# A change to a kernel

A Trainium2 kernel in raw Bass. Each change is traced through the code before it is run; then its result is given, and at the end why.

## The inputs

The reference program's inputs, by name, type and shape:

~~~text
L0_attn_x: float32 [1, 4096, 256]
L0_attn_Wq: float32 [256, 256]
L0_attn_bq: float32 [256]
L0_attn_Wk: float32 [2, 256, 256]
L0_attn_bk: float32 [2, 256]
L0_attn_Wv: float32 [2, 256, 256]
L0_attn_bv: float32 [2, 256]
L0_attn_Wo: float32 [256, 256]
L0_attn_bo: float32 [256]
L0_attn_ln_g: float32 [256]
L0_attn_ln_b: float32 [256]
L0_ffn_gate_w: float32 [256, 8]
L0_ffn_bias: float32 [8]
L0_ffn_up_w: float32 [8, 256, 1024]
L0_ffn_up_b: float32 [8, 1024]
L0_ffn_down_w: float32 [8, 1024, 256]
L0_ffn_down_b: float32 [8, 256]
L0_ffn_sw_up: float32 [256, 1024]
L0_ffn_sb_up: float32 [1024]
L0_ffn_sw_down: float32 [1024, 256]
L0_ffn_sb_down: float32 [256]
L0_c: float32 [1, 256]
L0_wmod: float32 [256, 1536]
~~~

## The kernel

This version passes the check below. Parts that the changes do not touch are left out, as marked.

~~~python
from contextlib import ExitStack
import concourse.bass as bass
from concourse import mybir
ALU = mybir.AluOpType
ACT = mybir.ActivationFunctionType
F32 = mybir.dt.float32
F32R = mybir.dt.float32r
BF16 = mybir.dt.bfloat16
U32 = mybir.dt.uint32
I32 = mybir.dt.int32
AX = mybir.AxisListType
P = 128
N, C = 4096, 256
NT = N // P
# ... lines 15 to 19 left out
E, TOPK = 8, 2
INNER = 4 * C
MK = INNER // P
TR = 2 * P
# ... lines 24 to 29 stand in the diff
SLOT = 4 * CK * INNER
EPS_LN, EPS = 1e-5, 1e-6
HALF = 512
SRAW = 229312 - 2 * CK * INNER * 4
class Map:
    def __init__(self, nc, start):
        self.nc, self.at = nc, start
# ... lines 37 to 44 left out
def adaln_block(nc, x, Wq, bq, Wk, bk, Wv, bv, Wo, bo, ln_g, ln_b, gate_w, gate_b, up_w, up_b,
# ... lines 46 to 48 left out
    sem = lambda name: ctx.enter_context(nc.semaphore(name))
    sx = nc.dram_tensor("shared_part", (N, 2 * C), F32, kind="Internal").ap()
    sx_half = sx.rearrange("n (a c) -> (n a) c", c=C)
# ... lines 52 to 55 left out
    waited = sem("waited")
    def wait(eng, semaphore, value):
        eng.wait_ge(semaphore, value)
        if not isinstance(value, int):
            eng.sem_inc(waited, 1)
# ... lines 61 to 74 left out
    keep = Map(nc, -(-nc.sbuf_base // 64) * 64)
# ... lines 76 to 78 left out
    X = keep("X", [P, NT, C], F32)
# ... lines 80 to 84 left out
    gate_fb = keep("gate_fb", [P, C], F32)
# ... lines 86 to 89 left out
    rowf = keep("rowf", [P, ETL], F32)
    nomf = keep("nomf", [P, ETL], F32)
    run = keep("run", [P, E], F32)
    expo = keep("expo", [P, 2, 128], F32)
    iota_e = keep("iota_e", [P, E], F32)
    reg_e = keep("reg_e", [P, E], F32)
    etab = keep("etab", [P, ETL], I32)
    ktab = keep("ktab", [P, ETL], I32)
# ... lines 98 to 103 stand in the diff
    su = att("su", [P, 2, CK, INNER], F32R)
    sd = att("sd", [P, 2, MK, C], F32R)
    wo_at = att.at
    wo = att("wo", [P, 2, CK, C], F32R)
# ... lines 108 to 154 left out
    b2 = Map(nc, after_q)
# ... lines 156 to 194 left out
    later = lambda g, n: not isinstance(g, int) or g >= n
# ... lines 196 to 200 left out
    with ExitStack() as mem, nc.Block() as block:
# ... lines 202 to 239 left out
        def _(pool):
            step = [0]
            def link(ins):
                step[0] += 1
                ins.then_inc(pool0, 1)
                pool.wait_ge(pool0, step[0])
# ... lines 246 to 256 left out
            for k in range(CK):
                ins = nc.gpsimd.affine_select(out=eye2[:, k], in_=eye2[:, k], compare_op=ALU.not_equal, fill=1.0,
# ... lines 259 to 319 left out
            def split(n):
                a, k, h = n // 4, n // 2 % 2, n % 2
                at = slice(h * INNER // 2, (h + 1) * INNER // 2)
                src = sraw[:, a, k, at]
# ... lines 324 to 337 left out
        def _(act):
# ... lines 339 to 342 left out
            def normal(g, t):
# ... lines 344 to 348 left out
                nc.scalar.activation(xn[:, g % XR, t, 0:C], X[:, n], ACT.Identity, bias=rs1[:, 3, n:n + 1],
                                     scale=rs1[:, 1, n:n + 1]).then_inc(xn_ok, 1)
            def high(g, k):
                act.wait_ge(tp1, 2 * g + k + 1)
                nc.scalar.copy(hT[:, g % 2, 0, k], psT[:, k]).then_inc(hi1, 1)
# ... lines 354 to 392 left out
            def scale_values():
                for i in range(KV):
                    act.wait_ge(v_eye, i + 1)
                    for k in range(CK):
                        nc.scalar.activation(wv[:, k, i * C:(i + 1) * C], wA[:, 3 + i, k], ACT.Copy,
                                             scale=s_col[:, k:k + 1]).then_inc(v_done, 1)
# ... lines 399 to 631 left out
        def _(dve):
# ... lines 633 to 665 left out
            def low(g, k):
                dve.wait_ge(hi1, 2 * g + k + 1)
                nc.vector.tensor_tensor(hT[:, g % 2, 1, k], psT[:, k], f32(hT[:, g % 2, 0, k]), ALU.subtract
                                        ).then_inc(lo1, 1)
# ... lines 670 to 686 left out
            def body(g, more):
# ... lines 688 to 697 left out
                def link(ins):
                    n[0] += 1
                    ins.then_inc(k_inv, 1)
                    dve.wait_ge(k_inv, INVERSE * g + n[0])
# ... lines 702 to 790 left out
    pf = b2("pf", [P, TG, TOPK], F32)
    post = b2("post", [P, 2, TG, TOPK], U32)
    dn = b2("dn", [P, 2, TG], F32)
# ... lines 794 to 799 stand in the diff
    upto = b2("upto", [P, E, E], F32)
    tsel = b2("tsel", [P, E, E], F32)
    tend = b2("tend", [P, E], F32)
# ... lines 803 to 806 left out
    gecm = tb("gecm", [P, ETL, E], F32)
    gej = tb("gej", [P, ETL, E], F32)
    tcmp = gej[:].rearrange("p j e -> p (j e)")[:, 0:E * NT // 2].rearrange("p (e t) -> p e t", e=E)
    tabf = b2("tabf", [P, 4, ETL], F32)
# ... lines 811 to 815 left out
    raw_up = raw("raw_up", [P, CK, INNER], F32)
    raw_dn = raw("raw_dn", [P, MK, C], F32)
    W = CK * INNER
    slot0, slot1 = Map(nc, q_at), Map(nc, phase)
    wup = [m(f"wup{i}", [P, 2, CK, INNER], F32R) for i, m in enumerate((slot0, slot1))]
    wdn = [m(f"wdn{i}", [P, 2, MK, C], F32R) for i, m in enumerate((slot0, slot1))]
    assert b2.at <= SRAW, (b2.at, SRAW)
    tb_c, tb_d, tb_pool, tab_ok, pad_st, db_in, up_in, dn_in, w_hi, w_ok = [sem(n) for n in (
        "tb_c", "tb_d", "tb_pool", "tab_ok", "pad_st", "db_in", "up_in", "dn_in", "w_hi", "w_ok")]
    bx = Map(nc, x_at)
    gx = bx("gx", [P, 2, 2, 2 * C], F32)
    fin = bx("fin", [P, 2, 2, C], F32)
    bs = bx("bs", [P, 2, C], F32)
    sm = bx("sm", [P, 2, C], F32)
    hin = bx("hin", [P, 2, 2, C], F32)
    meta = bx("meta", [P, 2, 2, META], F32)
    assert bx.at <= x_at + NT * C * 4
    h_in = [sem(f"h_in{i}") for i in range(2)]
    m_in = [sem(f"m_in{i}") for i in range(2)]
    def entry(eng, table, j, most):
        return eng.value_load(table[0:1, bass.ds(j, 1)], min_val=0, max_val=most)
    def load_rows(sp, row, u):
        sp.dma_start(hin[:, u], hs[bass.ds(row, TR), 0:C].rearrange("(h p) c -> p h c", p=P)).then_inc(h_in[u], 16)
    def load_tails(sp, row, u):
        sp.dma_start(meta[:, u], hs[bass.ds(row, TR), C:ROW].rearrange("(h p) c -> p h c", p=P)).then_inc(m_in[u], 16)
# ... lines 841 to 845 left out
    def split_hi(act, n, s, which=(0, 1)):
        for i in which:
            wait(act, (up_in, dn_in)[i], 16 * n + 16)
            src = (raw_up, raw_dn)[i][:].rearrange("p k n -> p (k n)")
            dst = (wup, wdn)[i][s][:, 0].rearrange("p k n -> p (k n)")
            for h in range(2):
                at = slice(h * W // 2, (h + 1) * W // 2)
                nc.scalar.copy(dst[:, at], src[:, at]).then_inc(w_hi, 1)
    def split_lo(dve, n, s, which=(0, 1)):
        for i in which:
            src = (raw_up, raw_dn)[i][:].rearrange("p k n -> p (k n)")
            hi, lo = [(wup, wdn)[i][s][:, a].rearrange("p k n -> p (k n)") for a in range(2)]
            for h in range(2):
                at = slice(h * W // 2, (h + 1) * W // 2)
                dve.wait_ge(w_hi, 4 * n + 2 * i + h + 1)
                ins = nc.vector.tensor_tensor(lo[:, at], src[:, at], f32(hi[:, at]), ALU.subtract)
            ins.then_inc(w_ok, 1)
# ... lines 863 to 879 left out
    with ExitStack() as mem, nc.Block() as block:
# ... lines 881 to 887 left out
        def _(pe):
            def body(g, q, att_on, ffn_on):
# ... lines 890 to 954 left out
                def rank():
                    pe.wait_ge(rt_oh, f + 1)
                    nc.tensor.matmul(psM[:, RANK:RANK + TG * E], tri[:], ohb[:].rearrange("p t e -> p (t e)"),
                                     start=True, stop=False, skip_group_check=True)
                    for t in range(TG - 1):
                        n = TG - 1 - t
                        nc.tensor.matmul(psM[:, RANK + (t + 1) * E:RANK + TG * E].rearrange("p (t e) -> p t e", e=E),
                                         one_b[:], ohb[:, t:t + 1].broadcast_to([P, n, E]), start=False,
                                         stop=(t == TG - 2), skip_group_check=True)
                    for t in range(TG):
                        mm = nc.tensor.matmul(psM[:, TOTAL:TOTAL + E], one_b[:], ohb[:, t], start=(t == 0),
                                              stop=(t == TG - 1))
                    mm.then_inc(rt_mm, 1)
                def up(m):
                    if later(f, 1) or m >= 2:
                        pe.wait_ge(u_g, MK * f + m - 1)
                    if m == 0:
                        pe.wait_ge(th_lo, 2 * f + 2)
                    n = 0
                    for k in range(CK):
                        for a, b in PASSES:
                            mm = nc.tensor.matmul(psU[:, m % 2], su[:, b, k, m * P:(m + 1) * P], h2T[:, r, a, k],
                                                  start=(n == 0), stop=(n == 5))
                            n += 1
                    mm.then_inc(u_mm, 1)
                def down(m):
                    pe.wait_ge(u_lo, MK * f + m + 1)
                    if m == 0 and later(f, 1):
                        pe.wait_ge(sh_ev, 2 * f)
                    for t in range(TG):
                        for n, (a, b) in enumerate(PASSES):
                            lhs = (ghi, glo)[a][:, m % 3, t * P:(t + 1) * P]
                            mm = nc.tensor.matmul(psY[:, t // 2, (t % 2) * C:(t % 2 + 1) * C], lhs, sd[:, b, m],
                                                  start=(m == 0 and t % 2 == 0 and n == 0),
                                                  stop=(m == MK - 1 and n == 2), skip_group_check=True)
                    mm.then_inc(d_mm, 1)
                def chunk(m):
                    if ffn_on:
                        if m < MK:
                            up(m)
                        if m >= 2:
                            down(m - 2)
# ... lines 997 to 1003 left out
                if att_on:
                    outs(1)
                chunk(1)
                if isinstance(g, int) and g == 0:
                    norms(3)
# ... lines 1009 to 1018 stand in the diff
                    turn_z(0)
                    turn_z(1)
                if ffn_on:
                    down(2)
                if att_on:
# ... lines 1024 to 1043 left out
        def _(act):
            def body(g, q, att_on, ffn_on):
                f, r = g - 1, 1 - q
                def high(mm, out, dst, k):
                    act.wait_ge(mm, 2 * g + k + 1)
                    nc.scalar.copy(dst[:, 0, k], psZ[:, k]).then_inc(out, 1)
# ... lines 1050 to 1058 left out
                def score():
                    act.wait_ge(gt_ev, f + 1)
                    nc.scalar.activation(sc[:], lg[:], ACT.Sigmoid).then_inc(gt_sc, 1)
                if not att_on:
# ... lines 1063 to 1069 stand in the diff
                    gelu(1)
                    score()
                    gelu(2)
                    gelu(3)
                if att_on:
# ... lines 1075 to 1079 left out
                if att_on and not (isinstance(g, int) and g == NG - 1):
                    g2 = g + 1
                    act.wait_ge(o_mm, 2 * g2)
                    src = qT[:, :, bass.ds(HALF * g2, HALF)]
                    nc.scalar.activation(q5[:], src, ACT.Identity, bias=expo[:, 0, 0:1]).then_inc(q_pre, 1)
# ... lines 1085 to 1094 left out
        def _(dve):
            def body(g, q, att_on, ffn_on):
# ... lines 1097 to 1106 left out
                first = isinstance(g, int) and g == 0
# ... lines 1108 to 1159 left out
                def low_g(m):
                    if ffn_on:
                        dve.wait_ge(u_hi, MK * f + m + 1)
                        nc.vector.tensor_tensor(glo[:, m % 3], gf[:, m % 2], f32(ghi[:, m % 3]), ALU.subtract
                                                ).then_inc(u_lo, 1)
                ROUTE = 20
                n = [0]
                def step(ins):
                    n[0] += 1
                    ins.then_inc(rt_dve, 1)
# ... lines 1170 to 1179 left out
                def best():
                    wait(dve, gt_sc, f + 1)
                    for t in range(TG):
                        step(nc.vector.max(mx[:, t], sc[:, t]))
# ... lines 1184 to 1194 stand in the diff
                    step(nc.vector.scalar_tensor_tensor(wt[:], mx[:, :, 0:TOPK], 0.1,
                                                        dn[:, 1].unsqueeze(2).broadcast_to([P, TG, TOPK]),
                                                        ALU.mult, ALU.mult))
                    if isinstance(f, int) and f == 0:
                        dve.wait_ge(h2_set, 1)
                    for k in range(TOPK):
                        last = nc.vector.tensor_tensor(wd[:, k], oh[:, k], wt[:, :, k:k + 1].broadcast_to([P, TG, E]),
# ... lines 1202 to 1206 left out
                def place():
# ... lines 1208 to 1212 left out
                    for k in range(TOPK):
                        nc.vector.tensor_tensor(rk2[:], rk[:], oh[:, k], ALU.mult).then_inc(pf_ok, 1)
                        dve.wait_ge(pf_ok, 2 * TOPK * f + 2 * k + 1)
                        nc.vector.tensor_reduce(pf[:, :, k], rk2[:], AX.X, ALU.add).then_inc(pf_ok, 1)
                        dve.wait_ge(pf_ok, 2 * TOPK * f + 2 * k + 2)
# ... lines 1218 to 1221 left out
                def shared_read(f):
                    dve.wait_ge(d_mm, MK * f + MK)
                    if later(f, 1):
                        dve.wait_ge(sh_st, 16 * f)
                    for h in range(2):
                        nc.vector.scalar_tensor_tensor(sh[:, 2 * h:2 * h + 2],
                                                       psY[:, h].rearrange("p (t c) -> p t c", c=C), 0.1,
                                                       sbd_row[:].unsqueeze(1).broadcast_to([P, 2, C]),
# ... lines 1230 to 1254 stand in the diff
                    gate_copy()
                out_stats(0)
                if ffn_on:
                    gate_read()
                    if later(f, 1):
# ... lines 1260 to 1292 left out
            def chain(ins):
                nn[0] += 1
                ins.then_inc(rq_ok, 1)
                dve.wait_ge(rq_ok, nn[0])
            tn = [0]
            def link(ins):
                tn[0] += 1
                ins.then_inc(tb_d, 1)
                dve.wait_ge(tb_d, tn[0])
            per_tile = lambda a: a.unsqueeze(1).broadcast_to([P, ETL, a.shape[-1]])
            def table_experts():
                dve.wait_ge(tb_c, 1)
                link(nc.vector.tensor_tensor(tcmp, run[:].unsqueeze(2).broadcast_to([P, E, NT // 2]), io_k[:], ALU.is_gt))
                link(nc.vector.tensor_reduce(ntl[:], tcmp, AX.X, ALU.add))
                link(nc.vector.tensor_tensor(tsel[:], upto[:], ntl[:].unsqueeze(1).broadcast_to([P, E, E]), ALU.mult))
                link(nc.vector.tensor_reduce(tend[:], tsel[:], AX.X, ALU.add))
                link(nc.vector.tensor_tensor(gecm[:], io_t[:].unsqueeze(2).broadcast_to([P, ETL, E]), per_tile(tend[:]),
                                             ALU.is_ge))
# ... lines 1311 to 1317 stand in the diff
                                             tend[:].unsqueeze(1).broadcast_to([P, E, E]), ALU.is_ge))
# ... lines 1319 to 1324 stand in the diff
                link(nc.vector.tensor_scalar(pari[:], ktab[:], 1, None, ALU.bitwise_and))
# ... lines 1326 to 1332 stand in the diff
                link(nc.vector.tensor_reduce(tabf[:, 2], gej[:, :, 0:E - 1], AX.X, ALU.add))
                link(nc.vector.scalar_tensor_tensor(nomf[:], io_t[:], float(TR), tabf[:, 2], ALU.mult, ALU.add))
# ... lines 1335 to 1349 stand in the diff
            pf_ok = sem("pf_ok")
            staggered(dve, body)
        @block.gpsimd
        def _(pool):
            def body(g, q, att_on, ffn_on):
# ... lines 1355 to 1364 left out
                def scatter():
# ... lines 1366 to 1368 left out
                    for t in range(TG):
                        for k in range(TOPK):
                            nc.gpsimd.indirect_dma_start(
                                out=hs[:, :], out_offset=bass.IndirectOffsetOnAxis(ap=post[:, r, t, k:k + 1], axis=0),
                                in_=h2[:, r, t], in_offset=None).then_inc(scat, 16)
# ... lines 1374 to 1384 left out
            def link(ins):
                n[0] += 1
                ins.then_inc(tb_pool, 1)
                wait(pool, tb_pool, n[0])
            link(nc.gpsimd.iota(io_t[:], [[1, ETL]], base=0, channel_multiplier=0,
# ... lines 1390 to 1395 stand in the diff
            link(nc.gpsimd.memset(prow[:], 0.0))
# ... lines 1397 to 1402 stand in the diff
            for e in range(E):
                sp.dma_start(hs[e * REG:e * REG + TR, :].rearrange("(h p) c -> p h c", p=P),
                             prow[:].unsqueeze(1).broadcast_to([P, 2, ROW])).then_inc(pad_st, 16)
            for g in range(NG):
                sp.dma_start(zero_v[:, TG * g:TG * g + TG, :], prow[:, 0:C].unsqueeze(1).broadcast_to([P, TG, C])
                             ).then_inc(zero_st, 16)
            for f in range(NG - 1):
                sp.wait_ge(sh_ev, 2 * f + 2)
                sp.dma_start(shd_v[:, bass.ds(TG * f, TG), :], sh[:]).then_inc(sh_st, 16)
                sp.wait_ge(x_ev, 2 * f + 2)
                sp.dma_start(xr_v[:, bass.ds(TG * f, TG), :], X[:, bass.ds(TG * f, TG), :]).then_inc(x_st, 16)
            sp.wait_ge(x_ev, 2 * NG)
            sp.dma_start(xr_v[:, TG * (NG - 1):NT, :], X[:, TG * (NG - 1):NT, :]).then_inc(x_st, 16)
            sp.wait_ge(tab_ok, 1)
            weights(sp, entry(sp, etab, 0, E - 1))
            sp.wait_ge(zero_st, 16 * NG)
            sp.wait_ge(x_st, 16 * NG)
            sp.wait_ge(scat, 16 * TG * TOPK * NG)
# ... lines 1421 to 1427 stand in the diff
    gu = b3("gu", [P, 2, 2, TR], F32)
    gTh = b3("gTh", [P, 2, MK, TR], F32R)
    gTl = b3("gTl", [P, 2, MK, TR], F32R)
    yc = b3("yc", [P, 2, C], F32)
    ys = b3("ys", [P, 2, 2, C], F32)
    top = b3("top", [P, 2, 2], F32)
    iota_h = b3("iota_h", [P, 2], F32)
    own = b3("own", [P, 2], F32)
    sec = b3("sec", [P, 2], F32)
    widx = b3("widx", [P, 2, 2], U32)
# ... lines 1438 to 1446 stand in the diff
    MC = MK // 2
    def tiles(eng, body, last=None):
        for j in range(4):
            body(j, j % 2, True, j // 2)
# ... lines 1451 to 1455 left out
        with ExitStack() as nest:
# ... lines 1457 to 1462 left out
            if last is not None:
                last(ET)
    def needed(eng, j):
        return eng.If_ne(eng.to_reg(entry(eng, stab, j, 2)), 2)
# ... lines 1467 to 1473 stand in the diff
        psE = mem.enter_context(nc.psum_tensor("psE", [P, 2, HALF], F32))
        @block.sync
        def _(sp):
# ... lines 1477 to 1481 left out
            def ahead(j):
                e = entry(sp, ntab, j, E - 1)
                k = entry(sp, ktab, j, E)
                with sp.If_ne(sp.to_reg(e), 0):
                    wait(sp, w_ok, 2 * k + 2)
                    weights(sp, e)
            def tails(j, u):
                row = entry(sp, rtab, j, E * REG - TR)
                if later(j, 2):
                    wait(sp, y_ok, 2 * j - 2)
                    wait(sp, s_ok, 2 * j - 2)
                load_tails(sp, row, u)
            def body(j, u, more, i):
                if isinstance(j, int) and j >= FULL:
# ... lines 1496 to 1505 stand in the diff
        @block.tensor
        def _(pe):
            def turn_h(j, u, i):
                pe.wait_ge(h_in[u], 16 * i + 16)
                if later(j, 1):
                    pe.wait_ge(ht_lo, j)
# ... lines 1512 to 1516 left out
            def up(j, u):
# ... lines 1518 to 1522 left out
                for s in range(2):
                    with pe.If_eq(pe.to_reg(slot), s):
                        pe.wait_ge(w_ok, 2 * k_exp + 1)
                        pe.wait_ge(ht_lo, j + 1)
                        for c in range(MC):
                            free(2 * c + 1)
                            for m in (2 * c, 2 * c + 1):
                                n = 0
                                for k in range(CK):
                                    for a, b in PASSES:
                                        mm = nc.tensor.matmul(psU[:, c, (m % 2) * TR:(m % 2 + 1) * TR],
                                                              wup[s][:, a, k, m * P:(m + 1) * P], eT[:, u, b, k],
# ... lines 1535 to 1541 stand in the diff
                    with pe.If_eq(pe.to_reg(slot), s):
                        if more:
                            turn_h(j + 2, u, i + 1)
                        pe.wait_ge(w_ok, 2 * k_exp + 2)
                        if later(j, 2):
# ... lines 1547 to 1567 stand in the diff
            def ahead(j, new, which):
                with act.If_ne(act.to_reg(new), 0):
# ... lines 1570 to 1576 stand in the diff
            def high(j, u):
                act.wait_ge(ht_mm, j + 1)
                nc.scalar.copy(eT[:, u, 0].rearrange("p k n -> p (k n)"), psH[:]).then_inc(ht_hi, 1)
            def chunk(j, u, e, c):
                wait(act, eu_mm, MC * j + c + 1)
                if later(j, 1) or c >= 2:
                    wait(act, eu_lo, MC * j + c - 1)
                for m in range(2):
                    nc.scalar.activation(gu[:, c % 2, m], psU[:, c, m * TR:(m + 1) * TR], ACT.Gelu,
                                         bias=ubias[:, bass.ds(e * MK + 2 * c + m, 1)]).then_inc(eu_g, 1)
                act.wait_ge(eu_g, MK * j + 2 * c + 2)
                if later(j, 2):
                    act.wait_ge(ey_mm, j - 1)
                nc.scalar.copy(gTh[:, u, 2 * c:2 * c + 2], gu[:, c % 2]).then_inc(eu_hi, 1)
# ... lines 1591 to 1595 left out
            def part_out(j, u, i, e):
                wait(act, ey_ev, j + 1)
                if later(j, 2):
                    wait(act, w_st[u], 32 * i)
                for h in range(2):
# ... lines 1601 to 1623 stand in the diff
        def _(dve):
            def ahead(j, new, which):
                with dve.If_ne(dve.to_reg(new), 0):
                    k = entry(dve, ktab, j, E)
                    slot = entry(dve, stab, j, 2)
                    for s in range(2):
                        with dve.If_eq(dve.to_reg(slot), 1 - s):
                            split_lo(dve, k + 1, s, which)
            def low(j, u):
                dve.wait_ge(ht_hi, j + 1)
                nc.vector.tensor_tensor(eT[:, u, 1].rearrange("p k n -> p (k n)"), psH[:],
                                        f32(eT[:, u, 0].rearrange("p k n -> p (k n)")), ALU.subtract).then_inc(ht_lo, 1)
            def low_g(j, u, c):
                dve.wait_ge(eu_hi, MC * j + c + 1)
                nc.vector.tensor_tensor(gTl[:, u, 2 * c:2 * c + 2], gu[:, c % 2],
                                        f32(gTh[:, u, 2 * c:2 * c + 2]), ALU.subtract).then_inc(eu_lo, 1)
            def targets(j, u, i):
                wait(dve, m_in[u], 16 * i + 16)
                if later(j, 2):
                    wait(dve, w_st[u], 32 * i)
                    wait(dve, o_st[u], 32 * i)
                tok, half, hi = [meta[:, u, :, n:n + 1].rearrange("p h a -> p (h a)") for n in (E + 1, E + 2, E + 3)]
                nc.vector.scalar_tensor_tensor(own[:], hi, nomf[:, bass.ds(j, 1)], hi, ALU.is_ge, ALU.mult).then_inc(ix_c, 1)
                wait(dve, ix_c, 2 * j + 1)
                nc.vector.scalar_tensor_tensor(sec[:], iota_h[:], rowf[:, bass.ds(j, 1)], own[:], ALU.add, ALU.is_equal
                                               ).then_inc(ix_c, 1)
                wait(dve, ix_c, 2 * j + 2)
                nc.vector.scalar_tensor_tensor(widx[:, u], sec[:], float(BIG), half, ALU.mult, ALU.add).then_inc(ix_ok, 1)
                nc.vector.scalar_tensor_tensor(oidx[:, u], sec[:], -float(BIG), tok, ALU.mult, ALU.add).then_inc(ix_ok, 1)
# ... lines 1653 to 1658 left out
            def total(j, u, landed, e):
# ... lines 1660 to 1665 left out
                if later(j, 1):
                    wait(dve, f_s, 2 * j)
                for h in range(2):
                    nc.vector.scalar_tensor_tensor(sm[:, h], yc[:, h], meta[:, u, h, bass.ds(e + 1, 1)], bs[:, h],
                                                   ALU.mult, ALU.add).then_inc(s_ok, 1)
            def largest(j):
                wait(dve, s_ok, 2 * j + 2)
                nc.vector.tensor_reduce(top[:, 0], sm[:], AX.X, ALU.max, apply_absolute_value=True).then_inc(f_c, 1)
                wait(dve, f_c, 3 * j + 1)
                nc.vector.tensor_scalar(top[:, 0], top[:, 0], EPS, None, ALU.add).then_inc(f_c, 1)
                wait(dve, f_c, 3 * j + 2)
                nc.vector.reciprocal(top[:, 1], top[:, 0]).then_inc(f_c, 1)
            def gated(j, u):
                wait(dve, f_c, 3 * j + 3)
                for h in range(2):
                    nc.vector.scalar_tensor_tensor(fin[:, u, h], sm[:, h], top[:, 1, h:h + 1], gate_fb[:],
                                                   ALU.mult, ALU.mult).then_inc(f_s, 1)
            def end(j, u, more):
                if more:
                    low_g(j + 1, 1 - u, 0)
                if later(j, 1):
                    largest(j - 1)
                if more:
                    low_g(j + 1, 1 - u, 1)
                if later(j, 1):
                    gated(j - 1, 1 - u)
                if more:
                    low_g(j + 1, 1 - u, 2)
            def start(j, u, i):
                e = entry(dve, etab, j - 1, E - 1)
# ... lines 1696 to 1708 stand in the diff
                        low(j + 2, u)
# ... lines 1710 to 1716 stand in the diff
                        low(j + 2, u)
                        low_g(j + 1, 1 - u, MC - 1)
                targets(j, u, i)
                ahead(j, new, (1,))
# ... lines 1721 to 1727 left out
            dve.wait_ge(io_ok, 1)
            tiles(dve, body, last)
        @block.gpsimd
        def _(pool):
            def gather(j, u, i):
# ... lines 1733 to 1762 stand in the diff
                    wait(pool, o_st[u], 32 * ((j + 1 - u) // 2))
            nc.gpsimd.iota(iota_h[:], [[P, 2]], base=0, channel_multiplier=1,
                           allow_small_or_imprecise_dtypes=True).then_inc(io_ok, 1)
# ... lines 1766 to 1789 left out
~~~

## The check

Each version is built for the chip and then run in the instruction-level simulator with its race detector on. The run must end, and the outputs must be finite and agree with the reference within bounds. A version can fail by a data race, a semaphore race, a deadlock, NaN or inf, wrong values, a read of memory that it has not written, or a refusal by the build. The simulator fills memory that was never written with NaN and refuses most reads of bytes that still belong to an earlier tile. The race detector takes semaphore waits and drains, with what follows from them, as order. Queue order serves between TensorE's matmuls and transposes, except in the row-tile case below; on another engine it does not order a compute instruction's write after an earlier compute instruction's read, whatever the distance. It also counts as data races, when nothing orders them, two engines on one PSUM bank and 32-partition quadrant, reads included; two matmuls from different row tiles of one tiling mode into one bank and quadrant; and two Pool instructions in which different Q7 cores both read or both write the same 16 partitions, the cores being counted from each operand's start partition. A wait on an engine's compute instruction covers its earlier compute instructions. Most reads of SBUF or PSUM bytes last written under another tensor's name are refused, padding included.

## Change 1, to the kernel above

~~~diff
--- before.py
+++ after.py
@@ -24,6 +24,7 @@
 REG = N + TR
 ET = N * TOPK // TR + E - 1
 ETL = ET + 1
+FULL = N * TOPK // TR
 BIG = 65536
 META = 16
 ROW = C + META
@@ -98,6 +99,7 @@
     stab = keep("stab", [P, ETL], I32)
     rtab = keep("rtab", [P, ETL], I32)
     ntab = keep("ntab", [P, ETL], I32)
+    vtab = keep("vtab", [P, ETL - FULL], I32)
     ubias = keep("ubias", [P, E * MK], F32)
     phase = keep.at
     att = Map(nc, phase)
@@ -794,6 +796,7 @@
     wt = b2("wt", [P, TG, TOPK], F32)
     wd = b2("wd", [P, 2, TG, E], F32)
     io_t = b2("io_t", [P, ETL], F32)
+    io_v = b2("io_v", [P, ETL - FULL], F32)
     io_k = b2("io_k", [P, E, NT // 2], F32)
     ntl = b2("ntl", [P, E], F32)
     used = b2("used", [P, E], F32)
@@ -1009,10 +1012,13 @@
                 if isinstance(g, int) and g == 1:
                     pe.wait_ge(gt_ev, 1)
                     norms(7)
-                chunk(2)
+                if att_on:
+                    chunk(2)
+                else:
+                    up(2)
+                    rank()
+                    down(0)
                 chunk(3)
-                if not att_on:
-                    rank()
                 if ffn_on:
                     up(4)
                 if att_on:
@@ -1063,7 +1069,7 @@
                     score()
                     for m in range(MK):
                         gelu(m)
-                    split_hi(act, 0, 0)
+                    split_hi(act, 0, 0, (0,))
                     return
                 if ffn_on:
                     gelu(0)
@@ -1184,11 +1190,15 @@
                     for t in range(TG):
                         step(nc.vector.max_index(ix[:, t], mx[:, t], sc[:, t]))
                 def choose():
+                    choose_two()
+                    choose_rest()
+                def choose_two():
                     step(nc.vector.tensor_copy(ixf[:], ix[:, :, 0:TOPK]))
                     for k in range(TOPK):
                         step(nc.vector.tensor_tensor(oh[:, k], iota_e[:].unsqueeze(1).broadcast_to([P, TG, E]),
                                                      ixf[:, :, k:k + 1].broadcast_to([P, TG, E]), ALU.is_equal))
                     nc.vector.tensor_tensor(ohb[:], oh[:, 0], oh[:, 1], ALU.add).then_inc(rt_oh, 1)
+                def choose_rest():
                     step(nc.vector.tensor_tensor(dn[:, 0], mx[:, :, 0], mx[:, :, 1], ALU.add))
                     step(nc.vector.tensor_scalar(dn[:, 0], dn[:, 0], EPS, None, ALU.add))
                     step(nc.vector.reciprocal(dn[:, 1], dn[:, 0]))
@@ -1230,25 +1240,28 @@
                                                        ALU.mult, ALU.add).then_inc(sh_ev, 1)
                 if not att_on:
                     gate_copy()
+                    shared_read(f - 1)
                     gate_read()
-                    shared_read(f - 1)
                     best()
+                    choose_two()
                     low_g(0)
+                    choose_rest()
+                    place()
                     low_g(1)
-                    choose()
                     low_g(2)
-                    place()
-                    low_g(3)
                     dve.wait_ge(rt_dve, ROUTE * NG)
                     table_experts()
+                    low_g(3)
+                    table_spans()
                     low_g(4)
+                    table_rows()
                     low_g(5)
+                    table_used()
+                    low_g(6)
                     table_slots()
-                    low_g(6)
                     low_g(7)
-                    table_rows()
+                    table_next()
                     shared_read(f)
-                    split_lo(dve, 0, 0, (0,))
                     return
                 out_read(0)
                 if ffn_on:
@@ -1311,7 +1324,7 @@
                 last = gecm[:, :, 0:E - 1]
                 link(nc.vector.tensor_reduce(tabf[:, 0], last, AX.X, ALU.add))
                 nc.vector.tensor_copy(etab[:], tabf[:, 0]).then_inc(tab_ok, 1)
-            def table_slots():
+            def table_used():
                 link(nc.vector.tensor_scalar(used[:], run[:], 0.0, None, ALU.is_gt))
                 link(nc.vector.tensor_tensor(tbeg[:], tend[:], ntl[:], ALU.subtract))
                 link(nc.vector.tensor_tensor(tsel[:], tend[:].unsqueeze(2).broadcast_to([P, E, E]),
@@ -1319,6 +1332,7 @@
                 link(nc.vector.tensor_reduce(nxt[:], tsel[:], AX.X, ALU.add))
                 link(nc.vector.scalar_tensor_tensor(nxt[:], nxt[:], float(E), nxt[:], ALU.is_lt, ALU.mult))
                 link(nc.vector.tensor_tensor(nxt[:], nxt[:], used[:], ALU.mult))
+            def table_slots():
                 link(nc.vector.tensor_tensor(gej[:], gecm[:], per_tile(used[:]), ALU.mult))
                 link(nc.vector.tensor_reduce(tabf[:, 1], gej[:], AX.X, ALU.add))
                 link(nc.vector.tensor_copy(ktab[:], tabf[:, 1]))
@@ -1326,7 +1340,7 @@
                 link(nc.vector.tensor_copy(tabf[:, 3], pari[:]))
                 link(nc.vector.scalar_tensor_tensor(tabf[:, 3], gecm[:, :, E - 1], 2.0, tabf[:, 3], ALU.mult, ALU.max))
                 nc.vector.tensor_copy(stab[:], tabf[:, 3])
-            def table_rows():
+            def table_spans():
                 last = gecm[:, :, 0:E - 1]
                 link(nc.vector.tensor_scalar(jump[:], ntl[:], -float(TR), float(REG), ALU.mult, ALU.add))
                 link(nc.vector.tensor_tensor(gej[:, :, 0:E - 1], last, per_tile(jump[:, 0:E - 1]), ALU.mult))
@@ -1335,15 +1349,21 @@
                 link(nc.vector.tensor_scalar(cap[:], run[:], -float(TR), 0.0, ALU.add, ALU.max))
                 link(nc.vector.tensor_tensor(cap[:], cap[:], reg_e[:], ALU.add))
                 link(nc.vector.tensor_tensor(dcap[:, 0:E - 1], cap[:, 1:E], cap[:, 0:E - 1], ALU.subtract))
+            def table_rows():
+                last = gecm[:, :, 0:E - 1]
                 link(nc.vector.tensor_tensor(gej[:, :, 0:E - 1], last, per_tile(dcap[:, 0:E - 1]), ALU.mult))
                 link(nc.vector.tensor_reduce(tabf[:, 1], gej[:, :, 0:E - 1], AX.X, ALU.add))
                 link(nc.vector.scalar_tensor_tensor(tabf[:, 1], tabf[:, 1], cap[:, 0:1], nomf[:], ALU.add, ALU.min))
                 link(nc.vector.tensor_scalar(tabf[:, 3], gecm[:, :, E - 1], -1.0, 1.0, ALU.mult, ALU.add))
                 link(nc.vector.tensor_tensor(tabf[:, 2], tabf[:, 1], tabf[:, 3], ALU.mult))
-                nc.vector.tensor_copy(rtab[:], tabf[:, 2])
-                nc.vector.tensor_copy(rowf[:], tabf[:, 2])
+                link(nc.vector.tensor_copy(rowf[:], tabf[:, 2]))
+                nc.vector.tensor_copy(rtab[:], tabf[:, 2]).then_inc(tab_ok, 1)
+            def table_next():
                 link(nc.vector.tensor_tensor(gej[:], io_t[:].unsqueeze(2).broadcast_to([P, ETL, E]), per_tile(tbeg[:]),
                                              ALU.is_equal))
+                link(nc.vector.tensor_reduce(tabf[:, 1, FULL:ETL], gej[:, FULL:ETL], AX.X, ALU.add))
+                link(nc.vector.tensor_scalar(tabf[:, 1, FULL:ETL], tabf[:, 1, FULL:ETL], 1.0, 32.0, ALU.min, ALU.mult))
+                nc.vector.tensor_tensor(vtab[:], tabf[:, 1, FULL:ETL], io_v[:], ALU.add)
                 link(nc.vector.tensor_tensor(gej[:], gej[:], per_tile(nxt[:]), ALU.mult))
                 link(nc.vector.tensor_reduce(tabf[:, 0], gej[:], AX.X, ALU.add))
                 nc.vector.tensor_copy(ntab[:], tabf[:, 0]).then_inc(tab_ok, 1)
@@ -1390,6 +1410,8 @@
                                 allow_small_or_imprecise_dtypes=True))
             link(nc.gpsimd.iota(io_k[:], [[0, E], [TR, NT // 2]], base=0, channel_multiplier=0,
                                 allow_small_or_imprecise_dtypes=True))
+            for j in range(FULL, ETL):
+                link(nc.gpsimd.memset(io_v[:, j - FULL:j - FULL + 1], float(32 * ((j - 1) // 2))))
             link(nc.gpsimd.memset(upto[:], 1.0))
             link(nc.gpsimd.affine_select(out=upto[:], in_=upto[:], compare_op=ALU.is_ge, fill=0.0, base=0,
                                          pattern=[[1, E], [-1, E]], channel_multiplier=0))
@@ -1397,6 +1419,12 @@
             link(nc.gpsimd.memset(prow[:, C + E + 1:C + E + 3], float(BIG)))
             nc.gpsimd.memset(prow[:, C + E + 3:C + E + 4], 2.0 * BIG).then_inc(tb_c, 1)
             staggered(pool, body)
+            for h in range(2):
+                at = slice(h * W // 2, (h + 1) * W // 2)
+                src, hi, lo = [a.rearrange("p k n -> p (k n)")[:, at] for a in (raw_up[:], wup[0][:, 0], wup[0][:, 1])]
+                pool.wait_ge(w_hi, h + 1)
+                ins = nc.gpsimd.tensor_tensor(lo, src, f32(hi), ALU.subtract)
+            ins.then_inc(w_ok, 1)
         @block.sync
         def _(sp):
             sp.wait_ge(tb_c, 1)
@@ -1421,7 +1449,6 @@
             sp.wait_ge(tab_ok, 2)
             load_rows(sp, entry(sp, rtab, 0, E * REG - TR), 0)
             load_rows(sp, entry(sp, rtab, 1, E * REG - TR), 1)
-            load_tails(sp, entry(sp, rtab, 0, E * REG - TR), 0)
     b3 = Map(nc, after_q)
     dbias = b3("dbias", [P, E, C], F32)
     eT = b3("eT", [P, 2, 2, CK, TR], F32R)
@@ -1438,9 +1465,10 @@
     oidx = b3("oidx", [P, 2, 2], U32)
     assert b3.at <= SRAW, (b3.at, SRAW)
     names = ("ht_mm", "ht_hi", "ht_lo", "eu_mm", "eu_g", "eu_hi", "eu_lo",
-             "ey_mm", "ey_ev", "y_ok", "s_ok", "b_ok", "ix_c", "ix_ok", "io_ok", "f_c", "f_s")
+             "ey_mm", "ey_ev", "y_ok", "s_ok", "b_ok", "ix_c", "ix_ok", "io_ok", "f_c", "f_s",
+             "e_half", "t_ev")
     (ht_mm, ht_hi, ht_lo, eu_mm, eu_g, eu_hi, eu_lo, ey_mm, ey_ev, y_ok, s_ok, b_ok, ix_c, ix_ok, io_ok, f_c, f_s,
-     ) = [sem(n) for n in names]
+     e_half, t_ev) = [sem(n) for n in names]
     g_in = [sem(f"g_in{i}") for i in range(2)]
     w_st = [sem(f"w_st{i}") for i in range(2)]
     o_st = [sem(f"o_st{i}") for i in range(2)]
@@ -1467,7 +1495,6 @@
     def unneeded(eng, j):
         return eng.If_eq(eng.to_reg(entry(eng, stab, j, 2)), 2)
     assert ET % 2 == 1
-    FULL = N * TOPK // TR
     with ExitStack() as mem, nc.Block() as block:
         psU = mem.enter_context(nc.psum_tensor("psUp", [P, MC, HALF], F32))
         psH = mem.enter_context(nc.psum_tensor("psH", [P, HALF], F32))
@@ -1496,10 +1523,11 @@
                     tails(j, u)
                 if more:
                     rows(j + 2, u)
+                if more:
+                    ahead(j + 1)
                 if not isinstance(j, int) or j + 1 < FULL:
                     tails(j + 1, 1 - u)
-                if more:
-                    ahead(j + 1)
+            load_tails(sp, entry(sp, rtab, 0, E * REG - TR), 0)
             sp.dma_start(dbias[:], down_b.partition_broadcast(P)).then_inc(db_in, 16)
             ahead(0)
             tiles(sp, body)
@@ -1535,7 +1563,7 @@
                                                               start=(n == 0), stop=(n == 5))
                                         n += 1
                             mm.then_inc(eu_mm, 1)
-            def down(j, u, more, i):
+            def down(j, u, more, i, final=False):
                 slot = entry(pe, stab, j, 2)
                 k_exp = entry(pe, ktab, j, E)
                 for s in range(2):
@@ -1547,21 +1575,35 @@
                             pe.wait_ge(ey_ev, j - 1)
                         pe.wait_ge(eu_lo, MC * j + MC)
                         for h in range(2):
+                            bank = u
+                            if final and h:
+                                pe.wait_ge(ey_ev, j)
+                                bank = 1 - u
                             n = 0
                             for m in range(MK):
                                 for a, b in PASSES:
-                                    mm = nc.tensor.matmul(psE[:, u, h * C:(h + 1) * C],
+                                    mm = nc.tensor.matmul(psE[:, bank, h * C:(h + 1) * C],
                                                           (gTh, gTl)[a][:, u, m, h * P:(h + 1) * P], wdn[s][:, b, m],
                                                           start=(n == 0), stop=(n == 3 * MK - 1))
                                     n += 1
+                            if final and not h:
+                                mm.then_inc(e_half, 1)
                         mm.then_inc(ey_mm, 1)
             turn_h(0, 0, 0)
             up(0, 0)
             turn_h(1, 1, 0)
             def body(j, u, more, i):
-                if more:
+                if not more:
+                    down(j, u, False, i, True)
+                elif isinstance(j, int) and j + 1 >= FULL:
+                    with unneeded(pe, j + 1):
+                        down(j, u, False, i, True)
+                    with needed(pe, j + 1):
+                        up(j + 1, 1 - u)
+                        down(j, u, True, i)
+                else:
                     up(j + 1, 1 - u)
-                down(j, u, more, i)
+                    down(j, u, True, i)
             tiles(pe, body)
         @block.scalar
         def _(act):
@@ -1570,7 +1612,10 @@
                     k = entry(act, ktab, j, E)
                     slot = entry(act, stab, j, 2)
                     if later(j, 1):
-                        wait(act, ey_mm, j)
+                        if 0 in which:
+                            wait(act, eu_mm, MC * j)
+                        else:
+                            wait(act, ey_mm, j)
                     for s in range(2):
                         with act.If_eq(act.to_reg(slot), 1 - s):
                             split_hi(act, k + 1, s, which)
@@ -1601,23 +1646,28 @@
                     nc.scalar.activation(ys[:, u, h], yc[:, h], ACT.Copy, scale=meta[:, u, h, bass.ds(e + 1, 1)]
                                          ).then_inc(y_ok, 1)
             def last(j):
-                part_out(j - 1, 1 - j % 2, (j - 1) // 2, entry(act, etab, j - 1, E - 1))
+                f, u = j - 1, 1 - j % 2
+                e = entry(act, etab, f, E - 1)
+                wait(act, w_st[u], 32 * (f // 2))
+                for h in range(2):
+                    act.wait_ge(t_ev, h + 1)
+                    nc.scalar.activation(ys[:, u, h], yc[:, h], ACT.Copy, scale=meta[:, u, h, bass.ds(e + 1, 1)]
+                                         ).then_inc(y_ok, 1)
             def body(j, u, more, i):
                 new = entry(act, ntab, j, E - 1)
                 if more:
                     e1 = entry(act, etab, j + 1, E - 1)
+                ahead(j, new, (0,))
                 if later(j, 1):
                     part_out(j - 1, 1 - u, i - 1 + u, entry(act, etab, j - 1, E - 1))
-                ahead(j, new, (0,))
                 if more and isinstance(j, int) and j + 1 >= FULL:
                     with needed(act, j + 1):
                         chunks(j + 1, 1 - u, e1)
-                    with unneeded(act, j + 1):
-                        high(j + 2, u)
                 elif more:
                     chunks(j + 1, 1 - u, e1)
                 ahead(j, new, (1,))
             high(0, 0)
+            split_hi(act, 0, 0, (1,))
             chunks(0, 0, entry(act, etab, 0, E - 1))
             tiles(act, body, last)
         @block.vector
@@ -1696,13 +1746,39 @@
                 result(j - 1, 1 - u, e)
                 total(j - 1, 1 - u, 32 * i + 32 * u, e)
             def last(j):
-                start(j, j % 2, j // 2)
-                end(j, j % 2, False)
+                f, u = j - 1, 1 - j % 2
+                e = entry(dve, etab, f, E - 1)
+                wait(dve, g_in[u], 32 * (f // 2) + 32)
+                wait(dve, s_ok, 2 * f)
+                wait(dve, f_s, 2 * f)
+                wait(dve, y_ok, 2 * f)
+                nc.vector.tensor_tensor(bs[:], gx[:, u, :, C:2 * C], gx[:, u, :, 0:C], ALU.add).then_inc(b_ok, 1)
+                for h in range(2):
+                    if h:
+                        dve.wait_ge(ey_mm, f + 1)
+                    else:
+                        dve.wait_ge(e_half, 1)
+                    nc.vector.tensor_tensor(yc[:, h:h + 1], psE[:, 1 - u if h else u, h * C:(h + 1) * C].unsqueeze(1),
+                                            dbias[:, bass.ds(e, 1), :], ALU.add).then_inc(t_ev, 1)
+                    dve.wait_ge(t_ev, h + 1)
+                    dve.wait_ge(b_ok, f + 1)
+                    nc.vector.scalar_tensor_tensor(sm[:, h], yc[:, h], meta[:, u, h, bass.ds(e + 1, 1)], bs[:, h],
+                                                   ALU.mult, ALU.add).then_inc(s_ok, 1)
+                    dve.wait_ge(s_ok, 2 * f + h + 1)
+                    nc.vector.tensor_reduce(top[:, 0, h:h + 1], sm[:, h:h + 1], AX.X, ALU.max, apply_absolute_value=True
+                                            ).then_inc(f_c, 1)
+                    dve.wait_ge(f_c, 3 * f + 3 * h + 1)
+                    nc.vector.tensor_scalar(top[:, 0, h:h + 1], top[:, 0, h:h + 1], EPS, None, ALU.add).then_inc(f_c, 1)
+                    dve.wait_ge(f_c, 3 * f + 3 * h + 2)
+                    nc.vector.reciprocal(top[:, 1, h:h + 1], top[:, 0, h:h + 1]).then_inc(f_c, 1)
+                    dve.wait_ge(f_c, 3 * f + 3 * h + 3)
+                    nc.vector.scalar_tensor_tensor(fin[:, u, h], sm[:, h], top[:, 1, h:h + 1], gate_fb[:],
+                                                   ALU.mult, ALU.mult).then_inc(f_s, 1)
             def body(j, u, more, i):
                 new = entry(dve, ntab, j, E - 1)
+                ahead(j, new, (0,))
                 if later(j, 1):
                     start(j, u, i)
-                ahead(j, new, (0,))
                 if more and isinstance(j, int) and j + 1 >= FULL:
                     with needed(dve, j + 1):
                         end(j, u, True)
@@ -1710,7 +1786,6 @@
                         low_g(j + 1, 1 - u, MC - 1)
                     with unneeded(dve, j + 1):
                         end(j, u, False)
-                        low(j + 2, u)
                 else:
                     end(j, u, more)
                     if more:
@@ -1733,30 +1808,52 @@
                 wait(pool, m_in[u], 16 * i + 16)
                 if later(j, 2):
                     wait(pool, s_ok, 2 * j - 2)
-                if later(j, 1):
+                if isinstance(j, int) and j >= FULL:
+                    wait(pool, w_st[u], 32 * i)
+                    landed = pool.value_load(vtab[0:1, j - FULL:j - FULL + 1], min_val=32, max_val=16 * ETL)
+                    wait(pool, w_st[1 - u], landed)
+                elif later(j, 1):
                     wait(pool, w_st[1 - u], 32 * i + 32 * u)
                 for h in range(2):
                     token = bass.IndirectOffsetOnAxis(ap=meta[:, u, h, 0:1].bitcast(U32), axis=0)
                     nc.gpsimd.indirect_dma_start(out=gx[:, u, h], out_offset=None, in_=sx[:, :], in_offset=token
                                                  ).then_inc(g_in[u], 16)
+            def part(j, u, h):
+                first = bass.IndirectOffsetOnAxis(ap=widx[:, u, h:h + 1], axis=0)
+                nc.gpsimd.indirect_dma_start(out=sx_half[:, :], out_offset=first, in_=ys[:, u, h], in_offset=None,
+                                             bounds_check=2 * N - 1, oob_is_err=False).then_inc(w_st[u], 16)
+            def finished(j, u, h):
+                token = bass.IndirectOffsetOnAxis(ap=oidx[:, u, h:h + 1], axis=0)
+                nc.gpsimd.indirect_dma_start(out=out[0], out_offset=token, in_=fin[:, u, h], in_offset=None,
+                                             bounds_check=N - 1, oob_is_err=False, compute_op=ALU.add).then_inc(o_st[u], 16)
             def body(j, u, more, i):
-                wait(pool, ix_ok, 2 * j + 2)
-                wait(pool, y_ok, 2 * j + 2)
-                wait(pool, g_in[u], 32 * i + 32)
-                for h in range(2):
-                    first = bass.IndirectOffsetOnAxis(ap=widx[:, u, h:h + 1], axis=0)
-                    nc.gpsimd.indirect_dma_start(out=sx_half[:, :], out_offset=first, in_=ys[:, u, h], in_offset=None,
-                                                 bounds_check=2 * N - 1, oob_is_err=False).then_inc(w_st[u], 16)
-                if not isinstance(j, int) or j + 1 < FULL:
+                def whole():
+                    wait(pool, ix_ok, 2 * j + 2)
+                    wait(pool, y_ok, 2 * j + 2)
+                    wait(pool, g_in[u], 32 * i + 32)
+                    for h in range(2):
+                        part(j, u, h)
                     gather(j + 1, 1 - u, i + u)
-                elif more:
+                    wait(pool, f_s, 2 * j + 2)
+                    for h in range(2):
+                        finished(j, u, h)
+                def halves():
+                    wait(pool, ix_ok, 2 * j + 2)
+                    wait(pool, g_in[u], 32 * i + 32)
+                    for h in range(2):
+                        wait(pool, y_ok, 2 * j + h + 1)
+                        part(j, u, h)
+                        wait(pool, f_s, 2 * j + h + 1)
+                        finished(j, u, h)
+                if not more:
+                    halves()
+                elif isinstance(j, int) and j + 1 >= FULL:
+                    with unneeded(pool, j + 1):
+                        halves()
                     with needed(pool, j + 1):
-                        gather(j + 1, 1 - u, i + u)
-                wait(pool, f_s, 2 * j + 2)
-                for h in range(2):
-                    token = bass.IndirectOffsetOnAxis(ap=oidx[:, u, h:h + 1], axis=0)
-                    nc.gpsimd.indirect_dma_start(out=out[0], out_offset=token, in_=fin[:, u, h], in_offset=None,
-                                                 bounds_check=N - 1, oob_is_err=False, compute_op=ALU.add).then_inc(o_st[u], 16)
+                        whole()
+                else:
+                    whole()
             def last(j):
                 for u in range(2):
                     wait(pool, w_st[u], 32 * ((j + 1 - u) // 2))
~~~

### Trace

1. Hunks in order.
   - FULL = 4096*2/256 = 32 moves up. ET = 39, ETL = 40.
   - `vtab` [P,8] I32 joins `keep`; `io_v` [P,8] F32 joins `b2`.
   - PE block 1: without attention, `up(2)`, `rank()`, `down(0)` replace `chunk(2)` and the later rank.
   - ACT splits only the up weights there. DVE `choose` is cut in two and the tables in six parts, reordered.
   - `tab_ok` now rises at etab, rtab and ntab.
   - Pool fills `io_v` and does the low split of `wup[0]`.
   - `load_tails` 0 goes to block 2. Semaphores `e_half` and `t_ev` are new.
   - SP `ahead(j+1)` goes before `tails(j+1)`. PE `down` gets `final`, with two `psE` banks.
   - ACT and DVE `ahead(.., (0,))` moves first. `last` on both is rewritten.
   - Pool: gather waits on `vtab`; `whole` and `halves` replace the body.

2. Space. The two new names hold 32 bytes each per partition. The totals behind the asserts are left out, so no sum can be formed.

3. Rank order. Can PE stall at `rank()`, waiting for `rt_oh` f+1?
   - DVE does gate_copy, `shared_read(f - 1)` (needs `d_mm` 8f, already reached), gate_read, best, choose_two. None needs `down(0)`.
   - gate_read stood before `low_g(0)` already, and `down(0)` needs `low_g(0)`, so the gate matmuls precede this place.
   - `place()` needs `rt_mm`, issued before `down(0)`; `low_g(1)` then feeds `down(1)`. `gelu(2)` can at most need `low_g(0)`. No cycle.
   - `rank` writes psM after `rt_oh`, which follows gate_read. The number of `step` calls is unchanged, so 20 * NG still holds.

4. Tables.
   - table_spans makes `nomf`, `cap` and `dcap` before table_rows reads them. table_used makes `used`, `nxt` and `tbeg` before slots and next.
   - `gej` is rewritten only after linked reduces. `tabf[:, 3]` in slots follows the linked read in rows. `tabf[:, 0]` is rewritten after links issued later than the etab copy, and those waits cover it.
   - In table_next, `tabf[:, 1, FULL:ETL]` is written after the linked `ktab` read; the unlinked `vtab` copy is its last reader.
   - `tab_ok` is 2 at rtab, which is what `load_rows` needs. ntab and vtab are read in block 2.

5. `vtab` numbers. `io_v` holds 32*((j-1)//2). An expert's first tile adds 32; `min` with 1.0 handles empty experts.
   - j=32: 480, or 512 for a first tile. The old value is 32*16 = 512.
   - j=33: 512 or 544, and the old value is 544. j=39 gives at most 640 = 16*40, inside the bound.
   - So a first tile waits for everything, and a continuing tile leaves out tile j-1.
   - Can different increments meet the shorter wait? ACT's part_out of j-1 waits `w_st[u]` at 32*((j-1)//2) before `y_ok`, and Pool's part(j-1) follows `y_ok`. The value is reached before newer increments exist. No semaphore race.

6. Does gather(j) touch rows that part(j-1) writes when both tiles have one expert?
   - Distinct rows of one expert are distinct tokens. But `cap` (run - TR) and the `ALU.min` with `nomf` pull an expert's last tile back over the previous one, so some hs rows are in both tiles.
   - Those tokens are gathered from `sx` while part(j-1) may be in flight. The Trainium skill's DMA page says nothing orders two DMAs except the completion semaphore.
   - `widx = sec*BIG + half` drops rows where `sec` is 1. `sec` is 1 where the row equals `hi` and `hi` is at least `nomf`, which by its use marks the token's later expert.
   - For the last expert every row is such a row, so part(j-1) writes nothing there and the overlap is harmless. Experts before it do have rows that write.
   - The hazard needs an overlapped continuing tile at j >= 32 of an expert before the last. With near 1024 rows each, the first seven take 28 to 35 tiles, typically 31 or 32, so expert 7 usually starts near tile 32. The case depends on the data.
   - Values survive even then: the overlapped row has `hi < nomf`, so its `oidx` is out of bounds and its total is discarded.

7. Early `ahead`.
   - ACT waits `eu_mm` MC*j, so up(j-1) has read the old `wup` slot. The down weights still wait `ey_mm` j. DVE follows through `w_hi`.
   - SP `ahead(j+1)` waits `w_ok` 2k+2, raised in a DVE body no later than j. That body needs tails(j) and rows(j+2), both issued earlier. It does not need tails(j+1). No cycle.

8. Pool's split of expert 0.
   - It waits `w_hi` 1 and 2, set by ACT on the two halves, and raises `w_ok` to 1. All operands are SBUF, one start partition. Each core stays on its 16 partitions.
   - DVE formerly did this after all tables. Whether `tb` (gecm, gej) lies over `wup[0][:, 1]` is in left-out lines; undecided.
   - ACT's `(1,)` split reaches `w_hi` 4 in block 2. The DVE half that takes it is left out.

9. Final tile f. The nest in `tiles` is left out. `last(j)` addresses j-1, which fits a call at the first unneeded j.
   - PE h=0 goes to bank u after `ey_ev` f-1, then `e_half` is 1. h=1 waits `ey_ev` f and goes to bank 1-u. DVE start(f) reads tile f-1 from bank 1-u and supplies that count, without needing the final down.
   - DVE reads h=0 in bank u while PE writes 1-u: separate banks. It reads h=1 after `ey_mm` f+1.
   - turn_h(j+2), high(j+2) and low(j+2) are removed together on the unneeded path, so their counts agree.

10. `last` on DVE and ACT.
   - `yc` is free after `s_ok` 2f and `y_ok` 2f, and `sm` after `f_s` 2f.
   - `f_c` starts at 3f and goes to 3f+3, then 3f+6, matching each wait. `fin` reuse is covered by targets(f), which waits `o_st[u]`.
   - ACT takes `yc` after `t_ev` 1 and 2, and `ys` after `w_st[u]`.
   - Pool `halves` needs `y_ok` 2f+1 then `f_s` 2f+1, next 2f+2 each. Both producers finish h=0 without the output of `halves`. `b_ok` f+1 fits one increment per tile; the earlier one is left out.

11. Weighing. Nothing certain on every schedule fails. The riskiest new access is the `sx` gather with the shorter wait. It closes for the last expert by the `widx` line and for first tiles by the +32; it stays open only if an earlier expert ends at tile 32 or later, which would be a data race. Second is Pool's early write to `wup[0]`. A pass is the likelier forecast.

Verdict before the run: it passes the check (chance of passing: 66 in 100).

### Result

The version failed with a semaphore race.

~~~text
SemaphoreRace: The program ends on core 0 but no engine of the core is ordered after these semaphore increments. Wait for each on core 0 before the program ends (a plain Pool drain also waits for Pool's own DMAs):
  semaphore $189 h_in1: SP (I-6833) (incremented it to 288)
~~~

## Trying a fix

The message says that SP's load on `h_in1` that raised it to 288 ends with nothing ordered after it. 288 = 16 * 18, so the load is the eighteenth on odd slots: tile 35, issued by `rows(j + 2, u)` at j = 33. Its wait is in `turn_h(j + 2, u, i + 1)`, which PE runs in `down` only under `more`. The change sends the final tile through `down(j, u, False, i, True)`, so that wait vanished with the turn, while SP still issues the rows. Tile 34's load was already waited for in body 32. Load and wait can be skipped together. Guarding `rows` by the same `needed` test does that; a bare PE wait would also serve but keep an unused load. The other printed last-tile loads have their waits or guards.

~~~diff
--- before.py
+++ after.py
@@ -1522,5 +1522,8 @@
                 if isinstance(j, int) and j >= FULL:
                     tails(j, u)
-                if more:
+                if more and isinstance(j, int) and j + 1 >= FULL:
+                    with needed(sp, j + 1):
+                        rows(j + 2, u)
+                elif more:
                     rows(j + 2, u)
                 if more:
~~~

SP now issues tile j+2's rows under the condition on which PE runs `turn_h(j + 2)`, so each `h_in` increment has its wait and earlier counts stay the same. Every needed tile still gets its rows. The new branch uses the `stab` test and needs another SP register. No buffer or semaphore is added. The remaining risk is a fault behind the end check, such as wrong values in the rewritten last tile; a pass is likely. Chance of passing: 83 in 100.

The patched version passed the check.

The run confirms that `rows(j + 2, u)` was the only load left unwaited in this run; the patched version was not run on a chip. The patch cures the fault: SP issues the load only under the test that leads PE to `turn_h`. It gives up no part of the change, at the price of one more branch on SP.

## Why change 1 failed

The rule comes from the message: some engine must be ordered after every DMA's increment before the program ends, by a wait or, for Pool's own DMAs, by a plain Pool drain. Before the change, PE's `down` still ran `turn_h(j + 2, u, i + 1)` for the last needed tile, and its wait on `h_in[u]` supplied that order although `high(j + 2, u)` and `low(j + 2, u)` only copied the turned rows for a tile that was not needed. No printed line of the unneeded path uses them, so harm on a chip is unclear (not run).

The trace in hindsight. Step 9 stopped short: "turn_h(j+2), high(j+2) and low(j+2) are removed together on the unneeded path, so their counts agree." That holds for the three among themselves, but the step never matched the removed wait on `h_in[u]` with its producer, which stands as context in the SP hunk: `rows(j + 2, u)` under `if more:`.

Step 11's "Nothing certain on every schedule fails" falls with it: once the tiles end early at this data, no schedule supplies the wait.

Step 6 left open a data-dependent race between the `sx` gather and part(j-1). The patched version has the same code there, so its pass does not settle that race for other data. Its reason that "the overlapped row has `hi < nomf`" does not fit the rows at risk: a row that part(j-1) writes is not its token's `hi` row, so `sec` is 0 for it again in tile j whatever `nomf` is. Its total is then discarded only if `tok` by itself is out of bounds, which lines left out decide.

To carry over. When an early-exit path drops a consumer of a prefetched tile, match each removed wait with the DMA that raises its semaphore. Where nothing else is ordered after that increment, skip the prefetch on that path under the same test, or let some engine wait for its final count before the program ends; for Pool's own DMAs a plain Pool drain also serves.
